# A change to a kernel

A Trainium2 kernel in raw Bass. Each change is traced through the code before it is run; then its result is given, and at the end why.

## The inputs

The reference program's inputs, by name, type and shape:

~~~text
L0_attn_x: float32 [8, 512, 256]
L0_attn_w_down_q: float32 [128, 256]
L0_attn_w_down_kv: float32 [128, 256]
L0_attn_w_up_q: float32 [1024, 128]
L0_attn_w_up_k: float32 [1024, 128]
L0_attn_w_up_v: float32 [1024, 128]
L0_attn_w_out: float32 [256, 1024]
L0_attn_ln_scale: float32 [256]
L0_attn_ln_bias: float32 [256]
L0_ffn_w1: float32 [1024, 256]
L0_ffn_b1: float32 [1024]
L0_ffn_w2: float32 [256, 1024]
L0_ffn_b2: float32 [256]
L1_attn_Wq: float32 [256, 256]
L1_attn_Wk: float32 [256, 256]
L1_attn_Wv: float32 [256, 256]
L1_attn_Wo: float32 [256, 256]
L1_ffn_Wg: float32 [256, 8]
L1_ffn_bg: float32 [8]
L1_ffn_W1: float32 [8, 256, 1024]
L1_ffn_b1: float32 [8, 1024]
L1_ffn_W2: float32 [8, 1024, 256]
L1_ffn_b2: float32 [8, 256]
~~~

## The kernel

This version passes the check below. Parts that the changes do not touch are left out, as marked.

~~~python
from contextlib import ExitStack
import numpy as np
import concourse.bass as bass
from concourse import mybir
F32 = mybir.dt.float32
F32R = mybir.dt.float32r
ALU = mybir.AluOpType
ACT = mybir.ActivationFunctionType
AX = mybir.AxisListType
P = 128
B, S, D = 8, 512, 256
T = B * S
NT = S // P
KC = D // P
H0, DH = 16, 64
NP = H0 // 2
FF = 1024
MC = FF // P
H1, DE = 16, 16
NE = 8
TT = T // P
TILE = 256
TB = TILE // P
# ... lines 24 to 30 stand in the diff
PE, DVE, ACTE, POOL = range(WORKERS)
class Stage:
    def __init__(self, nc, ctx, name):
        self.nc, self.ctx, self.name = nc, ctx, name
# ... lines 35 to 37 left out
    def sb(self, name, shape, dt=F32):
        return self.ctx.enter_context(self.nc.sbuf_tensor(f"{self.name}_{name}", shape, dt))
    def bank(self, name, shape=(P, 512)):
        return self.ctx.enter_context(self.nc.psum_tensor(f"{self.name}_{name}", list(shape), F32))
    def lasting(self, name):
        return self.ctx.enter_context(self.nc.semaphore(f"{self.name}_{name}"))
    def sem(self, name):
        s = self.lasting(name)
        self.cleared.append(s)
        return s
    def meet(self, eng, worker):
        eng.sem_inc(self.arrived, 1)
        eng.wait_ge(self.go[worker], 1)
        eng.sem_clear(self.go[worker])
    def lead(self, eng, workers=WORKERS):
        eng.wait_ge(self.arrived, workers)
        for s in self.cleared:
            eng.sem_clear(s)
        eng.sem_clear(self.arrived)
        for go in self.go[:workers]:
            eng.sem_inc(go, 1)
def product(nc, out, l_hi, l_lo, r_hi, r_lo, start, stop, **kw):
    nc.tensor.matmul(out, l_lo, r_hi, start=start, stop=False, **kw)
    nc.tensor.matmul(out, l_hi, r_lo, start=False, stop=False, **kw)
    return nc.tensor.matmul(out, l_hi, r_hi, start=False, stop=stop, **kw)
def layer_norm(nc, dve, x, out, stats, mean_var, var_eps, std, rstd, shift, ready, done, root_done):
    sem, n = done
# ... lines 65 to 71 left out
    nc.vector.tensor_scalar(var_eps, mean_var[:, :, 1], EPS, None, ALU.add).then_inc(sem, 1)
# ... lines 73 to 78 left out
    for t in range(tiles):
        nc.vector.tensor_scalar(out[:, t, :], x[:, t, :], rstd[:, t:t + 1], shift[:, t:t + 1],
                                ALU.mult, ALU.add).then_inc(sem, 1)
# ... lines 82 to 88 left out
def stage_f(nc, x, w1_rows, w1_t, w2_t, b1, b2, wd_t, ln_sb, ident_d, part, latents):
    with ExitStack() as ctx:
        st = Stage(nc, ctx, "f")
        sb, bank, sem = st.sb, st.bank, st.sem
        ident = sb("ident", [P, P])
        ones = sb("ones", [P, P])
        b1_c = sb("b1_c", [P, MC])
        b2_row = sb("b2_row", [P, D])
# ... lines 97 to 112 left out
        xT_hi = sb("xT_hi", [P, KC, S], F32R)
# ... lines 114 to 127 left out
        pU = [bank(f"pU{i}") for i in range(3)]
        pY = [bank(f"pY{i}", (P, 2, D)) for i in range(2)]
        loaded = st.lasting("loaded")
        ident_in = st.lasting("ident_in")
# ... lines 132 to 156 left out
        y_done = sem("y_done")
# ... lines 158 to 160 left out
        with nc.Block() as block:
            @block.sync
            def _(sp):
                def one(sp, b, more):
                    sp.wait_ge(stored, 16)
                    sp.sem_clear(stored)
                    sp.sem_inc(out_free, 1)
# ... lines 168 to 173 left out
                    sp.dma_start(tokens(part, b), out[:]).then_inc(stored, 16)
# ... lines 175 to 177 left out
                sp.dma_start(ident[:], ident_d).then_inc(ident_in, 16)
# ... lines 179 to 181 left out
                sp.dma_start(b1_c[:], b1).then_inc(loaded, 16)
                sp.dma_start(b2_row[:], b2).then_inc(loaded, 16)
# ... lines 184 to 186 left out
                sp.sem_inc(stored, 16)
# ... lines 188 to 194 left out
            def _(pool):
# ... lines 196 to 199 left out
                nc.gpsimd.tensor_tensor(wd_lo[:], wd[:], wd_hi[:], ALU.subtract).then_inc(wd_split, 1)
                st.meet(pool, POOL)
                with pool.Fori(0, B) as b:
                    nc.gpsimd.tensor_tensor(base[:], x_t[:], xn[:], ALU.add).then_inc(base_done, 1)
                    for c in range(KC):
# ... lines 205 to 207 left out
                        nc.gpsimd.tensor_tensor(hT_lo[:, c, :], hT[:, c, :], hT_hi[:, c, :],
                                                ALU.subtract).then_inc(hT_split, 1)
                    pool.wait_ge(base_done, 1)
                    for t in range(NT):
                        nc.gpsimd.tensor_tensor(base[:, t, :], base[:, t, :], b2_row[:],
                                                ALU.add).then_inc(base_done, 1)
# ... lines 214 to 316 left out
            def _(pe):
# ... lines 318 to 323 left out
                def one(more):
# ... lines 325 to 335 left out
                    for i in range(2):
                        for c in range(KC):
                            cols = slice((2 * c + i) * P, (2 * c + i + 1) * P)
# ... lines 339 to 375 left out
GROUP = 4
def stage_a(nc, wq_t, wk_t, wv_t, wo_t, rope_c, rope_s, neg_blocks_d, ident_d, part, latents, inverses, x1):
    with ExitStack() as ctx:
        st = Stage(nc, ctx, "a")
        sb, sem = st.sb, st.lasting
        ident = sb("ident", [P, P])
        neg_blocks = sb("neg_blocks", [P, NT, P])
        ones = sb("ones", [P, P], F32R)
        row_of = sb("row_of", [P, GROUP, DH])
# ... lines 385 to 388 left out
        w_hi = {n: sb(f"w{n}_hi", [P, f], F32R) for n, (_, f) in names.items()}
        w_lo = {n: sb(f"w{n}_lo", [P, f], F32R) for n, (_, f) in names.items()}
# ... lines 391 to 393 left out
        w_split = sem("w_split")
# ... lines 395 to 418 left out
        with ExitStack() as ctx2:
            raw = {n: ctx2.enter_context(nc.sbuf_tensor(f"a_raw_{n}", [P, f], F32)) for n, (_, f) in names.items()}
# ... lines 421 to 453 left out
        RQ = 2
# ... lines 455 to 469 left out
        def number(*what):
            rounds[what] = len(rounds)
# ... lines 472 to 509 left out
        with nc.Block() as block:
# ... lines 511 to 561 left out
            def _(pe):
# ... lines 563 to 567 left out
                def queries_and_keys(u):
# ... lines 569 to 571 left out
                    cols = slice(P * p, P * p + P)
# ... lines 573 to 576 left out
                def values(b, half, i):
                    pair, done = begin("values", b, half, i)
                    pe.wait_ge(latents_in, 16 * (b + 1))
                    cols = slice(half * 512, half * 512 + 512)
                    for j in range(2):
                        ts = slice((2 * i + j) * P, (2 * i + j + 1) * P)
# ... lines 583 to 585 left out
                def scores(u, t):
                    pair, done = begin("max", u, t)
                    pe.wait_ge(qk_hi_done, u + 1)
                    for h in range(2):
                        rows = slice(64 * h, 64 * h + 64)
# ... lines 591 to 598 left out
                def shifted(u, t):
# ... lines 600 to 605 left out
                    hi, lo = qk_hi[:, u % RQ, :, :], qk_lo[:, u % RQ, :, :]
                    for i, (k, q) in enumerate(((lo, hi), (hi, lo), (hi, hi))):
                        for h in range(2):
                            rows = slice(64 * h, 64 * h + 64)
# ... lines 610 to 612 left out
                    for h in range(2):
                        rows = slice(64 * h, 64 * h + 64)
# ... lines 615 to 637 left out
                def project_out(b, t):
                    pair, done = begin("out", b, t)
                    pe.wait_ge(norm_done, NP // 2 * (b + 1))
                    ts = slice(t * P, (t + 1) * P)
# ... lines 642 to 678 left out
            def _(dve):
# ... lines 680 to 697 left out
                def invert(g, half):
                    cols = slice(half * S // 2, (half + 1) * S // 2)
# ... lines 700 to 702 left out
                    nc.vector.reciprocal(inv[:, cols], pD[:, cols]).then_inc(inv_done, 1)
# ... lines 704 to 710 left out
                def add_out(b, t):
                    pair, read = wait_filled(dve, "out", b, t)
                    dve.wait_ge(part_in, 16 * (b + 1))
                    nc.vector.tensor_tensor(x_t[:, t, :], pair[:, 0, 0:D], x_t[:, t, :], ALU.add).then_inc(read, 1)
# ... lines 715 to 743 left out
            def _(act):
                def qk_high(u):
# ... lines 746 to 748 left out
                    nc.scalar.copy(qk_hi[:, u % RQ, :, :], by_cos[:, u % 2, :, :]).then_inc(qk_hi_done, 1)
                def values(b, half, i):
# ... lines 751 to 758 left out
                    act.sem_inc(read, 1)
                def take_values(u):
# ... lines 761 to 763 left out
                    nc.scalar.copy(att[:, u % RA, :], pA[:]).then_inc(att_out, 1)
# ... lines 765 to 784 left out
            def _(pool):
                def rope(u):
                    pool.wait_ge(swapped_in, 64 * (u + 1))
                    wait_read(pool, "qk", u)
                    nc.gpsimd.tensor_tensor(by_cos[:, u % 2, :, :], by_cos[:, u % 2, :, :], swapped[:],
                                            ALU.add).then_inc(rope_done, 1)
                def qk_low(u):
# ... lines 792 to 794 left out
                    nc.gpsimd.tensor_tensor(qk_lo[:, u % RQ, :, :], by_cos[:, u % 2, :, :], qk_hi[:, u % RQ, :, :],
                                            ALU.subtract).then_inc(qk_lo_done, 1)
                def add_up(u, t):
# ... lines 798 to 804 left out
                    nc.gpsimd.tensor_tensor(total[:, u % 2, :, :], before, pr[:, n % RP, :, :],
                                            ALU.add).then_inc(summed, 1)
# ... lines 807 to 819 left out
NC1 = KC
VG = D + NE
CL = 32
def stage_b(nc, wq_t, wk_t, wvg_t, wo_t, bg, own2_d, causal_d, blocks_d, before_d, ident_d,
            lower_d, ids_d, starts_d, thresholds_d, weights, x1, out, dens, invs, rows, dispatch):
# ... lines 825 to 831 stand in the diff
        before = sb("before", [P, NE, NE])
        bg_row = sb("bg_row", [P, NE])
        wo = sb("wo", [P, 4, D])
        names = {"q": (wq_t, KC * D), "k": (wk_t, KC * D), "v": (wvg_t, KC * VG)}
        w_hi = {n: sb(f"w{n}_hi", [P, f], F32R) for n, (_, f) in names.items()}
        w_lo = {n: sb(f"w{n}_lo", [P, f], F32R) for n, (_, f) in names.items()}
        raw = {n: sb(f"raw_{n}", [P, f]) for n, (_, f) in names.items()}
# ... lines 839 to 843 left out
        small = sb("small", [P, 4, NT])
        xT_hi = sb("xT_hi", [P, KC, S], F32R)
        xT_lo = sb("xT_lo", [P, KC, S], F32R)
# ... lines 847 to 856 stand in the diff
        den = sb("den", [P, 64])
        inv_rows = sb("inv_rows", [P, 4, S])
        lg = sb("lg", [P, NT, NE])
# ... lines 860 to 864 left out
        rank = sb("rank", [P, NT, NE])
# ... lines 866 to 874 left out
        slots = sb("slots", [P, 2, NT], mybir.dt.int32)
        pad = sb("pad", [P, TB, DW])
        thresholds = sb("thresholds", [P, NE, MAX_TRIPS - 1])
# ... lines 878 to 884 stand in the diff
        pS = st.bank("pS", (P, NC1, 8, CL))
        loaded = sem("loaded")
        w_split = sem("w_split")
# ... lines 888 to 904 left out
        o_done = sem("o_done")
# ... lines 906 to 913 left out
        gate_exp = sem("gate_exp")
        prior_step = sem("prior_step")
        slot_step = sem("slot_step")
# ... lines 917 to 922 stand in the diff
        def number(*what):
            rounds[what] = len(rounds)
        def number_slot(b, t):
            for c in range(NC1):
                if t < 3:
                    number("xqk"[t], b, c)
            if t == 3:
                for i in range(NT):
                    number("v", b, i)
                for c in range(NC1):
                    number("k_nat", b, c)
        for t in range(NT):
# ... lines 935 to 944 stand in the diff
        def wait_filled(eng, *what):
            n = rounds[what]
            eng.wait_ge(round_done[n % 2], n // 2 + 1)
            return pG[n % 2], round_read[n % 2]
        def wait_read(eng, *what):
            n = rounds[what]
            eng.wait_ge(round_read[n % 2], n // 2 + 1)
        with nc.Block() as block:
            @block.sync
            def _(sp):
# ... lines 955 to 958 left out
                def invert(b):
# ... lines 960 to 965 left out
                    sp.wait_ge(inv_out, 16 * (b + 1))
                    if b >= 1:
                        sp.wait_ge(norm_done, NT * b)
# ... lines 969 to 974 stand in the diff
                load(0)
                for n, (src, _) in names.items():
                    sp.dma_start(raw[n][:], src).then_inc(loaded, 16)
                for dst, src in ((ident, ident_d), (own2, own2_d), (causal, causal_d), (blocks, blocks_d),
                                 (before, before_d), (bg_row, bg), (wo, wo_t), (lower, lower_d), (ids, ids_d),
# ... lines 980 to 1000 stand in the diff
            def _(pe):
                def begin(*what):
                    n = rounds[what]
# ... lines 1004 to 1012 left out
                def project(w, b, out_c):
                    bank, done = begin(w, b, out_c)
                    wait_read(pe, "x", b, NC1 - 1)
                    for c in range(KC):
                        cols = slice(c * D + out_c * P, c * D + (out_c + 1) * P)
# ... lines 1018 to 1020 left out
                def values(b, t):
                    bank, done = begin("v", b, t)
                    ts = slice(t * P, (t + 1) * P)
                    for c in range(KC):
                        cols = slice(c * VG, (c + 1) * VG)
# ... lines 1026 to 1034 left out
                def scores(b, t):
                    n = NT * b + t
                    ts = slice(t * P, (t + 1) * P)
                    for c in range(NC1):
                        if t == 0:
                            wait_read(pe, "k", b, c)
                            pe.wait_ge(q_own_done, 2 * (NC1 * b + c + 1))
                        if n >= 1:
                            pe.wait_ge(masked, n)
                        for i in range(4):
                            rows = slice(32 * i, 32 * i + 32)
# ... lines 1046 to 1073 left out
                def weigh(b, t):
# ... lines 1075 to 1086 left out
                    last.then_inc(o_done, 1)
# ... lines 1088 to 1094 left out
                def rank(b):
                    bank, done = begin("rank", b)
                    pe.wait_ge(prior_step, (NT + 1) * (b + 1))
                    nc.tensor.matmul(bank[:, 0:NT * NE], lower[:], sel[:], start=True, stop=False)
                    nc.tensor.matmul(bank[:, 0:NT * NE], ones[:], prior[:, 0:NT, :], start=False, stop=True)
                    nc.tensor.matmul(bank[:, NT * NE:(NT + 1) * NE], ones[:], prior[:, NT, :], start=True,
                                     stop=True).then_inc(done, 1)
# ... lines 1102 to 1116 left out
                for b in range(B + 1):
                    for t in range(NT):
                        if b < B:
                            scores(b, t)
                            if t >= 1:
# ... lines 1122 to 1131 stand in the diff
                            for i in (2 * t - 4, 2 * t - 3):
                                project_out(b - 1, i)
            @block.vector
            def _(dve):
                def norm(b):
                    dve.wait_ge(x_in[b % RX], 16 * (b // RX + 1))
                    if b >= 2:
                        dve.wait_ge(sent[b % 2], 32 * NT * (b // 2))
                        wait_read(dve, "x", b - 2, NC1 - 1)
                    layer_norm(nc, dve, x_t[:, b % RX, :, :], xm[:, b % 2, :, 0:D], stats, mean_var, small[:, 0, :],
                               small[:, 1, :], small[:, 2, :], small[:, 3, :], None, (ln_step, LN_ALL * b), (root, b + 1))
                def x_low(b, c):
                    bank, read = wait_filled(dve, "x", b, c)
                    dve.wait_ge(xT_hi_done, NC1 * b + c + 1)
                    nc.vector.tensor_tensor(xT_lo[:, c, :], bank[:], xT_hi[:, c, :], ALU.subtract).then_inc(read, 1)
                def feature(w, b, c):
                    bank, read = wait_filled(dve, w, b, c)
                    dve.wait_ge(ex_done, 2 * NC1 * b + NC1 * (w == "k") + c + 1)
                    if b >= 2:
                        dve.wait_ge(o_done, NT * (b - 1))
                    nc.vector.scalar_tensor_tensor(out=(qT if w == "q" else kT)[:, b % 2, c, :], in0=bank[:], scalar=0.0,
                                                   in1=ex[:, c, :], op0=ALU.max, op1=ALU.add).then_inc(read, 1)
                def mask(b, t):
                    n = NT * b + t
                    if n >= 2:
                        dve.wait_ge(o_done, n - 1)
# ... lines 1158 to 1161 left out
                def take_state(b, t):
                    n = (NT - 1) * b + t
                    dve.wait_ge(state_done, n + 1)
                    if t == 0 and b >= 1:
                        dve.wait_ge(o_done, NT * (b - 1) + 2)
# ... lines 1167 to 1179 left out
                def normalise(b, t):
                    dve.wait_ge(inv_in, 64 * (b + 1))
                    ts = slice(t * P, (t + 1) * P)
                    nc.vector.tensor_tensor(o[:, b % 2, :, ts], o[:, b % 2, :, ts], inv_rows[:, :, ts],
                                            ALU.mult).then_inc(norm_done, 1)
                def add_out(b, t):
                    bank, read = wait_filled(dve, "out", b, t)
                    nc.vector.tensor_tensor(x_t[:, b % RX, t, :], bank[:, 0:D], x_t[:, b % RX, t, :],
                                            ALU.add).then_inc(read, 1)
                def over(m, shape):
                    return m[:].unsqueeze(2).to_broadcast(shape)
                def choose(b):
# ... lines 1192 to 1216 left out
                    step(9, nc.vector.tensor_tensor(more[:], more[:], same[:], ALU.add))
                    step(10, nc.vector.tensor_reduce(rank[:].rearrange("p t e -> p (t e)"), more[:], AX.X, ALU.add))
                    step(11, nc.vector.tensor_scalar(first[:], rank[:], 0.5, None, ALU.is_lt))
                    step(12, nc.vector.tensor_scalar(sel[:], rank[:], 1.5, None, ALU.is_lt))
                def count_tiles():
                    wait_read(dve, "rank", B - 1)
                    nc.vector.tensor_copy(counts[:], ranks[:, NT, :]).then_inc(counted, 1)
                    nc.vector.tensor_tensor(above[:], ranks[:, NT, :].unsqueeze(2).to_broadcast([P, NE, MAX_TRIPS - 1]),
                                            thresholds[:], ALU.is_gt).then_inc(counted, 1)
                    dve.wait_ge(counted, 2)
# ... lines 1227 to 1232 stand in the diff
                            x_low(b, c)
                        elif t < 3:
                            feature("xqk"[t], b, c)
                    if t == 3:
                        choose(b)
                norm(0)
                for i, n in enumerate(names):
                    dve.wait_ge(w_split, i + 1)
                    nc.vector.tensor_tensor(w_lo[n][:], raw[n][:], w_hi[n][:], ALU.subtract).then_inc(w_lo_done, 1)
# ... lines 1242 to 1244 left out
                for b in range(B + 1):
                    for t in range(NT):
# ... lines 1247 to 1250 left out
                        if b >= 1:
                            if t == 1:
                                invert(b - 1)
                            if t == 2:
                                for i in range(NT):
# ... lines 1256 to 1262 stand in the diff
                                add_out(b - 1, i)
                    if b + 2 < B:
                        norm(b + 2)
            @block.scalar
            def _(act):
# ... lines 1268 to 1270 left out
                def x_high(b, c):
# ... lines 1272 to 1274 left out
                    nc.scalar.copy(xT_hi[:, c, :], bank[:]).then_inc(xT_hi_done, 1)
# ... lines 1276 to 1285 left out
                def values(b, t):
                    bank, read = wait_filled(act, "v", b, t)
                    if b >= 2:
                        act.wait_ge(o_done, NT * (b - 1))
# ... lines 1290 to 1292 left out
                    nc.scalar.copy(v[:, b % 2, t, :, 0:DE], bank[:, 0:D].rearrange("p (h d) -> p h d", d=DE)).then_inc(read, 1)
# ... lines 1294 to 1302 left out
                def take_out(b, t):
                    act.wait_ge(o_done, NT * b + t + 1)
                    if b >= 2 and t == 0:
                        wait_filled(act, "out", b - 2, NT - 1)
                    nc.scalar.copy(o[:, b % 2, :, t * P:(t + 1) * P], pO[:]).then_inc(o_out, 1)
                def take_ranks(b):
                    bank, read = wait_filled(act, "rank", b)
                    if b >= 1:
                        act.wait_ge(slot_step, SLOT * b)
                    nc.scalar.copy(ranks[:], bank[:, 0:(NT + 1) * NE].rearrange("p (t e) -> p t e", e=NE)).then_inc(read, 1)
                def make(b, t):
# ... lines 1314 to 1318 left out
                    if t == 3:
                        for i in range(NT):
                            values(b, i)
                        for c in range(NC1):
# ... lines 1323 to 1326 left out
                for n in names:
                    nc.scalar.copy(w_hi[n][:], raw[n][:]).then_inc(w_split, 1)
                act.wait_ge(fills, 2)
                for t in range(NT):
                    make(0, t)
# ... lines 1332 to 1344 stand in the diff
                    nc.gpsimd.memset(dst[:], value).then_inc(fills, 1)
                nc.gpsimd.memset(xm[:, :, :, D:DW], 0.0).then_inc(fills, 1)
                pool.wait_ge(fills, 5)
                pool.wait_ge(loaded, 16 * (len(names) + 11))
                def own_queries(b):
                    for c in range(NC1):
# ... lines 1351 to 1356 left out
                def add_state(b, t):
                    pool.wait_ge(state_out, (NT - 1) * b + t + 1)
                    if b >= 1:
                        pool.wait_ge(o_done, NT * (b - 1) + t + 2)
                    if t == 2:
                        pool.wait_ge(state_sum, (NT - 2) * b + 1)
                    nc.gpsimd.tensor_tensor(state[:, t, :, :, :], state[:, t - 1, :, :, :], part[:],
                                            ALU.add).then_inc(state_sum, 1)
                def add_chosen(b):
                    pool.wait_ge(gate_step, GATE * (b + 1))
                    if b >= 1:
                        wait_read(pool, "rank", b - 1)
# ... lines 1369 to 1371 left out
                    for t in range(NT):
                        pool.wait_ge(prior_step, (NT + 1) * b + t + 1)
                        nc.gpsimd.tensor_tensor(prior[:, t + 1, :], prior[:, t, :], sel[:, t, :], ALU.add).then_inc(prior_step, 1)
                def find_slots(b):
                    wait_read(pool, "rank", b)
# ... lines 1377 to 1392 left out
                def send(b):
                    for t in range(NT):
                        for i in range(2):
                            pool.indirect_dma_start(out=rows, out_offset=bass.IndirectOffsetOnAxis(ap=slots[:, i, t:t + 1], axis=0),
                                                    in_=xm[:, b % 2, t, :], in_offset=None).then_inc(sent[b % 2], 16)
                nc.gpsimd.tensor_scalar(pad[:, :, D:D + 1], ids[:, 0:TB].unsqueeze(2), float(T), None, ALU.add).then_inc(fills, 1)
                pool.wait_ge(fills, 6)
                own_queries(0)
                for b in range(B):
                    add_chosen(b)
# ... lines 1403 to 1431 stand in the diff
        xT_lo = sb("xT_lo", [P, KC, TILE], F32R)
        h = sb("h", [P, RH, TILE])
        h_hi = sb("h_hi", [P, RH, TILE], F32R)
        h_lo = sb("h_lo", [P, RH, TILE], F32R)
        y = sb("y", [P, TB, D])
        ids_f = sb("ids_f", [P, TB])
        ids = sb("ids", [P, TB], mybir.dt.int32)
# ... lines 1439 to 1449 stand in the diff
        xT_done = sem("xT_done")
        xT_hi_done = sem("xT_hi_done")
        xT_lo_done = sem("xT_lo_done")
        up_done = [sem(f"up_done{i}") for i in range(RH)]
        relu_done = [sem(f"relu_done{i}") for i in range(RH)]
        h_lo_done = [sem(f"h_lo_done{i}") for i in range(RH)]
        down_done = sem("down_done")
        y_done = sem("y_done")
        y_free = sem("y_free")
        y_sent = sem("y_sent")
        ids_in = sem("ids_in")
        ids_done = sem("ids_done")
        def tiles_of(eng, e):
# ... lines 1463 to 1468 stand in the diff
        with nc.Block() as block:
            @block.sync
            def _(sp):
# ... lines 1472 to 1486 stand in the diff
            @block.tensor
            def _(pe):
                def transposes():
                    seen(pe, x_in, 16)
                    for c in range(KC):
                        for t in range(TB):
                            last = nc.tensor.transpose(pX[c][:, t * P:(t + 1) * P], x_t[:, t, c * P:(c + 1) * P], ident[:])
# ... lines 1494 to 1519 stand in the diff
                            up(w, m)
                            if m >= LAG:
                                down(w, m - LAG)
                            if m == MC - 3:
                                transposes()
                        for m in range(MC - LAG, MC):
                            down(w, m)
            @block.scalar
            def _(act):
                def x_high():
                    for c in range(KC):
                        act.wait_ge(xT_done, c + 1)
# ... lines 1532 to 1549 stand in the diff
                def x_low():
                    for c in range(KC):
                        dve.wait_ge(xT_hi_done, c + 1)
                        if c == KC - 1:
# ... lines 1554 to 1567 stand in the diff
                            nc.vector.tensor_tensor(h_lo[:, m % RH, :], h[:, m % RH, :], h_hi[:, m % RH, :],
                                                    ALU.subtract).then_inc(h_lo_done[m % RH], 1)
                        x_low()
                        seen(dve, y_free, 1)
                        for t in range(TB):
# ... lines 1573 to 1594 stand in the diff
                    seen(pool, ids_done, 1)
                    for t in range(TB):
                        if t == TB - 1:
# ... lines 1598 to 1613 stand in the diff
    c, s = np.cos(freqs), np.sin(freqs)
    return (np.ascontiguousarray(np.concatenate([c, c, c, c])).astype(np.float32),
            np.ascontiguousarray(np.concatenate([s, -s, s, -s])).astype(np.float32))
def neg_blocks():
    m = np.zeros((P, NT, P), np.float32)
# ... lines 1619 to 1629 left out
def lay_out(a):
    even, odd = np.arange(0, DH, 2), np.arange(1, DH, 2)
    rows = (DH * np.arange(H0)[:, None] + np.concatenate([even, odd])[None]).ravel()
# ... lines 1633 to 1635 left out
    return {
# ... lines 1637 to 1652 left out
        "l1_wq": by_chunk(a["L1_attn_Wq"].T),
        "l1_wk": by_chunk(a["L1_attn_Wk"].T),
        "l1_wvg": by_chunk(np.concatenate([a["L1_attn_Wv"].T, a["L1_ffn_Wg"]], 1)),
        "l1_wo": by_group(a["L1_attn_Wo"].T),
        "bg": np.broadcast_to(a["L1_ffn_bg"], (P, NE)),
        "own2_d": np.repeat(np.tile(np.eye(2, dtype=np.float32), (4, 1)), DE, axis=0),
        "causal_d": np.triu(np.ones((P, P), np.float32)),
# ... lines 1660 to 1668 stand in the diff
        "lower_d": np.triu(np.ones((P, P), np.float32), 1),
        "before_d": np.broadcast_to(np.tril(np.ones((NE, NE)), -1).astype(np.float32), (P, NE, NE)),
# ... lines 1671 to 1678 stand in the diff
    def of(names):
        return [aps[n] for n in names.split()]
    stage_f(nc, *of("x w1_rows w1_t w2_t b1 b2 wd_t ln_sb ident_d part latents"))
    stage_a(nc, *of("wq_t wk_t wv_t wo_t rope_c rope_s neg_blocks ident_d part latents inverses x1"))
    with ExitStack() as ctx:
# ... lines 1684 to 1690 stand in the diff
    arrays = {n: np.ascontiguousarray(v) for n, v in lay_out({k: np.asarray(v) for k, v in inputs.items()}).items()}
    nc = bacc.Bacc("TRN2", target_bir_lowering=False, num_devices=1)
    aps = {n: nc.dram_tensor(f"in_{n}", a.shape, F32, kind="ExternalInput").ap() for n, a in arrays.items()}
    for n, shape in SCRATCH.items():
        aps[n] = nc.dram_tensor(f"mid_{n}", shape, F32, kind="Internal").ap()
    aps["out"] = nc.dram_tensor("out_x", (T + TILE, D), F32, kind="ExternalOutput").ap()
    program(nc, aps)
    result = run_bass_kernel_spmd(nc, [{f"in_{n}": a for n, a in arrays.items()}], core_ids=[0])
    return result.results[0]["out_x"][:T].reshape(B, S, D)
~~~

## The check

Each version is built for the chip and then run in the instruction-level simulator with its race detector on. The run must end, and the outputs must be finite and agree with the reference within bounds. A version can fail by a data race, a semaphore race, a deadlock, NaN or inf, wrong values, a read of memory that it has not written, or a refusal by the build. The simulator fills memory that was never written with NaN and refuses most reads of bytes that still belong to an earlier tile.

## Change 1, to the kernel above

~~~diff
--- before.py
+++ after.py
@@ -24,7 +24,9 @@
 MAX_TRIPS = T // TILE
 CAP = T + TILE
 DW = D + 16
-WIDE = 2 * KC * FF + MC + D
+WIDE = 2 * KC * FF
+CHUNKS = 4
+CHUNK = WIDE // CHUNKS
 EPS = 1e-5
 SCALE = 1.0 / 8.0
 WORKERS = 4
@@ -825,7 +827,7 @@
     with ExitStack() as ctx:
         st = Stage(nc, ctx, "b")
         sb, sem = st.sb, st.lasting
-        ident = sb("ident", [P, P])
+        ident = dispatch.ident
         own2 = sb("own2", [P, 2])
         causal = sb("causal", [P, P])
         blocks = sb("blocks", [P, 8, CL])
@@ -847,10 +849,10 @@
         ex = sb("ex", [P, NC1, S])
         qT = sb("qT", [P, 2, NC1, S])
         kT = sb("kT", [P, 2, NC1, S])
-        q_own = sb("q_own", [P, 2, NC1, 2, S])
+        q_own = dispatch.own
         k_nat = sb("k_nat", [P, 2, NT - 1, D])
         v = sb("v", [P, 2, NT, H1, CL])
-        a = sb("a", [P, 2, 4, NC1, 2, P])
+        a = dispatch.scores
         state = sb("state", [P, NT - 1, NC1, 8, CL])
         part = sb("part", [P, NC1, 8, CL])
         o = sb("o", [P, 2, 4, S])
@@ -878,7 +880,7 @@
         above = sb("above", [P, NE, MAX_TRIPS - 1])
         n_trips = sb("n_trips", [P, NE])
         counts = sb("counts", [P, NE], mybir.dt.int32)
-        trips = dispatch.trips
+        trips, rest = dispatch.trips, dispatch.rest
         pG = [st.bank(f"pG{i}") for i in range(2)]
         pA = st.bank("pA", (P, 4, S))
         pO = st.bank("pO", (P, 4, P))
@@ -917,6 +919,9 @@
         sent = [sem(f"sent{i}") for i in range(2)]
         counted = sem("counted")
         padded = sem("padded")
+        dispatched = sem("dispatched")
+        first_hi = sem("first_hi")
+        first_lo = sem("first_lo")
         stored = [sem(f"stored{i}") for i in range(RX)]
         GATE, SLOT = 12, 9
         rounds = {}
@@ -935,10 +940,10 @@
             number_slot(0, t)
         for b in range(B + 1):
             for t in range(NT):
+                if b < B and t == 2:
+                    number("rank", b)
                 if b + 1 < B:
                     number_slot(b + 1, t)
-                if b < B and t == 1:
-                    number("rank", b)
                 if b >= 1 and t >= 2:
                     for i in (2 * t - 4, 2 * t - 3):
                         number("out", b - 1, i)
@@ -969,6 +974,13 @@
                     for j in range(4):
                         sp.dma_start(inv_rows[32 * j:32 * j + 16, :, :].rearrange("p g q -> p (g q)"),
                                      invs[b % 2, j:j + 1, :].to_broadcast([16, 4 * S])).then_inc(inv_in, 16)
+                def end_experts():
+                    sp.wait_ge(counted, 5)
+                    sp.dma_start(out[T:T + TILE, :].rearrange("(t p) d -> p t d", p=P), pad[:, :, 0:D]).then_inc(padded, 16)
+                    for e in range(NE):
+                        count = sp.value_load(counts[0:1, e:e + 1], min_val=0, max_val=T)
+                        sp.dma_start(rows[bass.ds(count + e * CAP, TILE), :].rearrange("(t p) d -> p t d", p=P),
+                                     pad[:]).then_inc(padded, 16)
                 def store(b):
                     wait_read(sp, "out", b, NT - 1)
                     sp.dma_start(tokens(out, b), x_t[:, b % RX, :, :]).then_inc(stored[b % RX], 16)
@@ -980,21 +992,17 @@
                                  (starts, starts_d), (thresholds, thresholds_d)):
                     sp.dma_start(dst[:], src).then_inc(loaded, 16)
                 load(1)
-                sp.dma_start(dispatch.raw[:], weights[0:P, :]).then_inc(padded, 16)
+                sp.dma_start(dispatch.raw[:], weights[0:P, :]).then_inc(dispatched, 16)
                 for b in range(B + 1):
                     if b + 2 < B:
                         load(b + 2)
                     if b >= 1:
                         invert(b - 1)
+                        if b == B:
+                            end_experts()
                         store(b - 1)
-                    if b == B - 1:
-                        sp.wait_ge(counted, 4)
-                        sp.dma_start(out[T:T + TILE, :].rearrange("(t p) d -> p t d", p=P), pad[:, :, 0:D]).then_inc(padded, 16)
-                        for e in range(NE):
-                            count = sp.value_load(counts[0:1, e:e + 1], min_val=0, max_val=T)
-                            sp.dma_start(rows[bass.ds(count + e * CAP, TILE), :].rearrange("(t p) d -> p t d", p=P),
-                                         pad[:]).then_inc(padded, 16)
-                sp.wait_ge(padded, 16 * (NE + 2))
+                sp.wait_ge(dispatched, 16)
+                sp.wait_ge(padded, 16 * (NE + 1))
                 for i in range(RX):
                     sp.wait_ge(stored[i], 16 * B // RX)
             @block.tensor
@@ -1122,10 +1130,10 @@
                                 from_state(b, t)
                             if t < NT - 1:
                                 update_state(b, t)
+                        if b < B and t == 2:
+                            rank(b)
                         if b + 1 < B:
                             make(b + 1, t)
-                        if b < B and t == 1:
-                            rank(b)
                         if b < B:
                             weigh(b, t)
                         if b >= 1 and t >= 2:
@@ -1227,6 +1235,7 @@
                     nc.vector.tensor_reduce(n_trips[:], above[:], AX.X, ALU.add).then_inc(counted, 1)
                     dve.wait_ge(counted, 3)
                     nc.vector.tensor_scalar(trips[:], n_trips[:], 1.0, None, ALU.add).then_inc(counted, 1)
+                    nc.vector.tensor_scalar(rest[:], n_trips[:], 1.0, float(CHUNKS - 1), ALU.add, ALU.min).then_inc(counted, 1)
                 def make(b, t):
                     for c in range(NC1):
                         if t == 0:
@@ -1256,7 +1265,7 @@
                                     normalise(b - 1, i)
                         if b + 1 < B:
                             make(b + 1, t)
-                        if b == B - 1 and t == 2:
+                        if b == B - 1 and t == 3:
                             count_tiles()
                         if b >= 1 and t >= 2:
                             for i in (2 * t - 4, 2 * t - 3):
@@ -1332,13 +1341,18 @@
                 norm_root(1)
                 for b in range(B):
                     for t in range(NT):
+                        if t == 2:
+                            take_ranks(b)
                         if b + 1 < B:
                             make(b + 1, t)
-                        if t == 1:
-                            take_ranks(b)
                         take_out(b, t)
                     if b + 2 < B:
                         norm_root(b + 2)
+                act.wait_ge(o_done, NT * B)
+                act.wait_ge(dispatched, 16)
+                for i in range(CHUNKS):
+                    part_ = slice(i * CHUNK, (i + 1) * CHUNK)
+                    nc.scalar.copy(dispatch.w_hi[:, part_], dispatch.raw[:, part_]).then_inc(first_hi, 1)
             @block.gpsimd
             def _(pool):
                 for dst, value in ((v, 1.0), (inv_rows, 0.0), (ones, 1.0), (pad, 0.0)):
@@ -1403,29 +1417,28 @@
                     add_state(b, 1)
                     if b + 1 < B:
                         own_queries(b + 1)
+                    add_state(b, 2)
                     find_slots(b)
-                    add_state(b, 2)
                     send(b)
+                for i in range(CHUNKS):
+                    part_ = slice(i * CHUNK, (i + 1) * CHUNK)
+                    pool.wait_ge(first_hi, i + 1)
+                    nc.gpsimd.tensor_tensor(dispatch.w_lo[:, part_], dispatch.raw[:, part_], dispatch.w_hi[:, part_],
+                                            ALU.subtract).then_inc(first_lo, 1)
+                pool.wait_ge(first_lo, CHUNKS)
                 for i in range(2):
                     pool.wait_ge(sent[i], 32 * NT * (B // 2))
-def stage_c(nc, weights, ident_d, rows, out, dispatch):
+def stage_c(nc, weights, b1, b2, rows, out, dispatch):
     with ExitStack() as ctx:
         st = Stage(nc, ctx, "c")
         sb, sem = st.sb, st.lasting
-        trips = dispatch.trips
-        raw = [dispatch.raw, sb("raw", [P, WIDE])]
-        ident = sb("ident", [P, P])
-        w1_hi = [sb(f"w1_hi{i}", [P, KC, FF], F32R) for i in range(2)]
-        w1_lo = [sb(f"w1_lo{i}", [P, KC, FF], F32R) for i in range(2)]
-        w2_hi = [sb(f"w2_hi{i}", [P, MC, D], F32R) for i in range(2)]
-        w2_lo = [sb(f"w2_lo{i}", [P, MC, D], F32R) for i in range(2)]
-        b1_c = [sb(f"b1_c{i}", [P, MC]) for i in range(2)]
-        b2_row = [sb(f"b2_row{i}", [P, D]) for i in range(2)]
-        parts = ((0, KC * FF), (KC * FF, 2 * KC * FF), (2 * KC * FF, 2 * KC * FF + MC), (2 * KC * FF + MC, WIDE))
-        raw1 = [r[:, slice(*parts[0])].rearrange("p (c f) -> p c f", f=FF) for r in raw]
-        raw2 = [r[:, slice(*parts[1])].rearrange("p (m d) -> p m d", d=D) for r in raw]
-        raw_b1 = [r[:, slice(*parts[2])] for r in raw]
-        raw_b2 = [r[:, slice(*parts[3])] for r in raw]
+        ident, trips, rest = dispatch.ident, dispatch.trips, dispatch.rest
+        RW = 3
+        w_hi = [dispatch.w_hi] + [sb(f"w_hi{i}", [P, WIDE], F32R) for i in range(1, RW)]
+        w_lo = [dispatch.w_lo] + [sb(f"w_lo{i}", [P, WIDE], F32R) for i in range(1, RW)]
+        raw = [dispatch.raw] + [sb(f"raw{i}", [P, WIDE]) for i in range(1, RW)]
+        b1_c = sb("b1_c", [P, NE, MC])
+        b2_row = sb("b2_row", [P, NE, D])
         RH, LAG = 4, 3
         x_t = sb("x_t", [P, TB, DW])
         xT_hi = sb("xT_hi", [P, KC, TILE], F32R)
@@ -1439,11 +1452,10 @@
         pX = [st.bank(f"pX{c}", (P, TILE)) for c in range(KC)]
         pU = [st.bank(f"pU{i}", (P, TILE)) for i in range(RH)]
         pY = [st.bank(f"pY{t}", (P, D)) for t in range(TB)]
-        ident_in = sem("ident_in")
-        first_hi = sem("first_hi")
-        first_lo = sem("first_lo")
-        raw_in = [sem(f"raw_in{i}") for i in range(2)]
-        w_split = sem("w_split")
+        b1_in = sem("b1_in")
+        b2_in = sem("b2_in")
+        raw_in = [sem(f"raw_in{i}") for i in range(RW)]
+        w_step = sem("w_step")
         splits = sem("splits")
         x_in = sem("x_in")
         x_free = sem("x_free")
@@ -1463,6 +1475,8 @@
             return eng.value_load(trips[0:1, e:e + 1], min_val=1, max_val=MAX_TRIPS)
         def row_of(e, i):
             return nc.s_assert_le(i, MAX_TRIPS - 1) * TILE + e * CAP
+        def load_weights(eng, e):
+            eng.dma_start(raw[e % RW][:], weights[e * P:(e + 1) * P, :]).then_inc(raw_in[e % RW], 16)
         def seen(eng, s, n):
             eng.wait_ge(s, n)
             eng.sem_clear(s)
@@ -1472,15 +1486,13 @@
                 def load(at):
                     seen(sp, x_free, 1)
                     sp.dma_start(x_t[:], rows[bass.ds(at, TILE), :].rearrange("(t p) d -> p t d", p=P)).then_inc(x_in, 16)
-                def load_weights(e):
-                    if e >= 2:
-                        sp.wait_ge(splits, e - 1)
-                    sp.dma_start(raw[e % 2][:], weights[e * P:(e + 1) * P, :]).then_inc(raw_in[e % 2], 16)
-                sp.dma_start(ident[:], ident_d).then_inc(ident_in, 16)
+                sp.dma_start(b1_c[:], b1).then_inc(b1_in, 16)
                 sp.sem_inc(x_free, 1)
                 for e in range(NE):
-                    if e + 1 < NE:
-                        load_weights(e + 1)
+                    if e >= 1 and e + 2 < NE:
+                        if e >= 2:
+                            sp.wait_ge(splits, e - 1)
+                        load_weights(sp, e + 2)
                     with sp.Fori(0, tiles_of(sp, e)) as i:
                         load(row_of(e, i))
                 load(0)
@@ -1494,26 +1506,24 @@
                         last.then_inc(xT_done, 1)
                 def up(w, m):
                     for c in range(KC):
-                        cols = slice(m * P, (m + 1) * P)
-                        last = product(nc, pU[m % RH][:], w1_hi[w][:, c, cols], w1_lo[w][:, c, cols], xT_hi[:, c, :],
+                        last = product(nc, pU[m % RH][:], w_hi[w][:, c * FF + m * P:c * FF + (m + 1) * P],
+                                       w_lo[w][:, c * FF + m * P:c * FF + (m + 1) * P], xT_hi[:, c, :],
                                        xT_lo[:, c, :], c == 0, c == KC - 1)
                     last.then_inc(up_done[m % RH], 1)
                 def down(w, m):
                     seen(pe, h_lo_done[m % RH], 1)
+                    cols = slice(KC * FF + m * D, KC * FF + (m + 1) * D)
                     for t in range(TB):
                         ts = slice(t * P, (t + 1) * P)
-                        last = product(nc, pY[t][:], h_hi[:, m % RH, ts], h_lo[:, m % RH, ts], w2_hi[w][:, m, :],
-                                       w2_lo[w][:, m, :], m == 0, m == MC - 1)
+                        last = product(nc, pY[t][:], h_hi[:, m % RH, ts], h_lo[:, m % RH, ts], w_hi[w][:, cols],
+                                       w_lo[w][:, cols], m == 0, m == MC - 1)
                         if m == MC - 1:
                             last.then_inc(down_done, 1)
-                pe.wait_ge(ident_in, 16)
                 transposes()
                 for e in range(NE):
-                    w = e % 2
+                    w = e % RW
                     if e:
                         pe.wait_ge(splits, e)
-                    else:
-                        pe.wait_ge(first_lo, 2)
                     with pe.Fori(0, tiles_of(pe, e)):
                         seen(pe, xT_lo_done, KC)
                         for m in range(MC):
@@ -1532,18 +1542,18 @@
                         nc.scalar.copy(xT_hi[:, c, :], pX[c][:]).then_inc(xT_hi_done, 1)
                     act.sem_clear(xT_done)
                     act.sem_inc(x_free, 1)
-                nc.scalar.copy(w1_hi[0][:], raw1[0]).then_inc(first_hi, 1)
                 x_high()
-                for dst, src in ((w2_hi[0], raw2[0]), (b1_c[0], raw_b1[0]), (b2_row[0], raw_b2[0])):
-                    nc.scalar.copy(dst[:], src).then_inc(first_hi, 1)
+                load_weights(nc.scalar, 1)
+                act.dma_start(b2_row[:], b2).then_inc(b2_in, 16)
+                load_weights(nc.scalar, 2)
+                act.wait_ge(b1_in, 16)
                 for e in range(NE):
-                    w = e % 2
                     with act.Fori(0, tiles_of(act, e)):
                         for m in range(MC):
                             seen(act, up_done[m % RH], 1)
                             for dst in (h, h_hi):
                                 nc.scalar.activation(dst[:, m % RH, :], pU[m % RH][:], ACT.Relu,
-                                                     bias=b1_c[w][:, m:m + 1]).then_inc(relu_done[m % RH], 1)
+                                                     bias=b1_c[:, e, m:m + 1]).then_inc(relu_done[m % RH], 1)
                         x_high()
             @block.vector
             def _(dve):
@@ -1554,14 +1564,10 @@
                             dve.sem_clear(xT_hi_done)
                         nc.vector.tensor_tensor(xT_lo[:, c, :], pX[c][:], xT_hi[:, c, :],
                                                 ALU.subtract).then_inc(xT_lo_done, 1)
-                dve.wait_ge(first_hi, 1)
-                nc.vector.tensor_tensor(w1_lo[0][:], raw1[0], w1_hi[0][:], ALU.subtract).then_inc(first_lo, 1)
                 x_low()
-                dve.wait_ge(first_hi, 4)
-                nc.vector.tensor_tensor(w2_lo[0][:], raw2[0], w2_hi[0][:], ALU.subtract).then_inc(first_lo, 1)
                 dve.sem_inc(y_free, 1)
+                dve.wait_ge(b2_in, 16)
                 for e in range(NE):
-                    w = e % 2
                     with dve.Fori(0, tiles_of(dve, e)):
                         for m in range(MC):
                             seen(dve, relu_done[m % RH], 2)
@@ -1573,22 +1579,22 @@
                             dve.wait_ge(down_done, t + 1)
                             if t == TB - 1:
                                 dve.sem_clear(down_done)
-                            nc.vector.tensor_tensor(y[:, t, :], pY[t][:], b2_row[w][:], ALU.add).then_inc(y_done, 1)
+                            nc.vector.tensor_tensor(y[:, t, :], pY[t][:], b2_row[:, e, :], ALU.add).then_inc(y_done, 1)
             @block.gpsimd
             def _(pool):
-                def split(e):
-                    w = e % 2
-                    pool.wait_ge(raw_in[w], 16 * ((e + 1) // 2))
-                    for dst, src in ((b1_c, raw_b1), (b2_row, raw_b2), (w1_hi, raw1), (w2_hi, raw2)):
-                        nc.gpsimd.tensor_copy(dst[w][:], src[w]).then_inc(w_split, 1)
-                    pool.wait_ge(w_split, 4)
-                    for dst, src, hi in ((w1_lo, raw1, w1_hi), (w2_lo, raw2, w2_hi)):
-                        nc.gpsimd.tensor_tensor(dst[w][:], src[w], hi[w][:], ALU.subtract).then_inc(w_split, 1)
-                    seen(pool, w_split, 6)
-                    pool.sem_inc(splits, 1)
-                def send(at):
+                def split_high(e, at):
+                    w, part = e % RW, bass.ds(at, CHUNK)
+                    nc.gpsimd.tensor_copy(w_hi[w][:, part], raw[w][:, part]).then_inc(w_step, 1)
+                def split_low(e, at):
+                    w, part = e % RW, bass.ds(at, CHUNK)
+                    seen(pool, w_step, 1)
+                    nc.gpsimd.tensor_tensor(w_lo[w][:, part], raw[w][:, part], w_hi[w][:, part],
+                                            ALU.subtract).then_inc(w_step, 1)
+                    seen(pool, w_step, 1)
+                def load_ids(at):
                     pool.dma_start(ids_f[:], rows[bass.ds(at, TILE), D:D + 1].rearrange("(t p) o -> p (t o)", p=P),
                                    allow_slow_non_contiguous=True).then_inc(ids_in, 16)
+                def send():
                     pool.wait_ge(ids_in, 16)
                     pool.wait_ge(y_done, 1)
                     nc.gpsimd.tensor_copy(ids[:], ids_f[:]).then_inc(ids_done, 1)
@@ -1598,16 +1604,35 @@
                             seen(pool, y_done, TB)
                         pool.indirect_dma_start(out=out, out_offset=bass.IndirectOffsetOnAxis(ap=ids[:, t:t + 1], axis=0),
                                                 in_=y[:, t, :], in_offset=None, compute_op=ALU.add).then_inc(y_sent, 16)
+                def settle():
                     pool.wait_ge(y_sent, 16 * TB)
                     for s in (ids_in, y_sent):
                         pool.dma_reset(range(s.num, s.num + 1))
                         pool.sem_clear(s)
                     pool.sem_inc(y_free, 1)
                 for e in range(NE):
-                    if e + 1 < NE:
-                        split(e + 1)
+                    ahead = e + 2 < NE
+                    if e == 0:
+                        pool.wait_ge(raw_in[1], 16)
+                        for c in range(CHUNKS):
+                            split_high(1, c * CHUNK)
+                            split_low(1, c * CHUNK)
+                        pool.sem_inc(splits, 1)
+                    if ahead:
+                        pool.wait_ge(raw_in[(e + 2) % RW], 16 * (1 + (e + 2) // RW - ((e + 2) % RW == 0)))
                     with pool.Fori(0, tiles_of(pool, e)) as i:
-                        send(row_of(e, i))
+                        load_ids(row_of(e, i))
+                        if ahead:
+                            split_high(e + 2, (i % CHUNKS) * CHUNK)
+                        send()
+                        if ahead:
+                            split_low(e + 2, (i % CHUNKS) * CHUNK)
+                        settle()
+                    if ahead:
+                        with pool.Fori(pool.value_load(rest[0:1, e:e + 1], min_val=1, max_val=CHUNKS - 1), CHUNKS) as i:
+                            split_high(e + 2, i * CHUNK)
+                            split_low(e + 2, i * CHUNK)
+                        pool.sem_inc(splits, 1)
 def rope_tables():
     inv_freq = 1.0 / 10000.0 ** (np.arange(0, DH, 2, dtype=np.float32) / DH)
     freqs = np.outer(np.arange(S, dtype=np.float32), inv_freq)[:, (2 * np.arange(32)) % 32].T
@@ -1660,9 +1685,9 @@
         "blocks_d": np.repeat(np.repeat(np.eye(8, dtype=np.float32), DE, axis=0)[:, :, None], CL, axis=2),
         "weights": np.concatenate([
             a["L1_ffn_W1"].reshape(NE, KC, P, FF).transpose(0, 2, 1, 3).reshape(NE, P, -1),
-            a["L1_ffn_W2"].reshape(NE, MC, P, D).transpose(0, 2, 1, 3).reshape(NE, P, -1),
-            a["L1_ffn_b1"].reshape(NE, MC, P).transpose(0, 2, 1),
-            np.broadcast_to(a["L1_ffn_b2"][:, None, :], (NE, P, D))], 2).reshape(NE * P, WIDE),
+            a["L1_ffn_W2"].reshape(NE, MC, P, D).transpose(0, 2, 1, 3).reshape(NE, P, -1)], 2).reshape(NE * P, WIDE),
+        "e_b1": a["L1_ffn_b1"].reshape(NE, MC, P).transpose(2, 0, 1),
+        "e_b2": np.broadcast_to(a["L1_ffn_b2"], (P, NE, D)),
         "ids": np.arange(T, dtype=np.float32).reshape(TT, P).T,
         "starts": np.broadcast_to(CAP * np.arange(NE, dtype=np.float32), (P, NT, NE)),
         "thresholds": np.broadcast_to(TILE * np.arange(1, MAX_TRIPS, dtype=np.float32), (P, NE, MAX_TRIPS - 1)),
@@ -1671,8 +1696,17 @@
     }
 class Dispatch:
     def __init__(self, nc, ctx):
-        self.trips = ctx.enter_context(nc.sbuf_tensor("d_trips", [P, NE], mybir.dt.int32))
-        self.raw = ctx.enter_context(nc.sbuf_tensor("d_raw", [P, WIDE], F32))
+        def sb(name, shape, dt=F32):
+            return ctx.enter_context(nc.sbuf_tensor(f"d_{name}", shape, dt))
+        self.ident = sb("ident", [P, P])
+        self.trips = sb("trips", [P, NE], mybir.dt.int32)
+        self.rest = sb("rest", [P, NE], mybir.dt.int32)
+        self.raw = sb("raw", [P, WIDE])
+        with ExitStack() as early:
+            self.scores = early.enter_context(nc.sbuf_tensor("d_scores", [P, 2, 4, NC1, 2, P], F32))
+            self.own = early.enter_context(nc.sbuf_tensor("d_own", [P, 2, NC1, 2, S], F32))
+        self.w_hi = sb("w_hi", [P, WIDE], F32R)
+        self.w_lo = sb("w_lo", [P, WIDE], F32R)
 SCRATCH = {"part": (T, D), "x1": (T + S, D), "latents": ((B + 1) * P, 4 * S), "inverses": (2, 2, GROUP, S),
            "dens": (2, 4, 4 * S), "invs": (2, 4, 4 * S), "rows": (NE * CAP, DW)}
 def program(nc, aps):
@@ -1684,7 +1718,7 @@
         dispatch = Dispatch(nc, ctx)
         stage_b(nc, *of("l1_wq l1_wk l1_wvg l1_wo bg own2_d causal_d blocks_d before_d ident_d lower_d ids starts "
                         "thresholds weights x1 out dens invs rows"), dispatch)
-        stage_c(nc, *of("weights ident_d rows out"), dispatch)
+        stage_c(nc, *of("weights e_b1 e_b2 rows out"), dispatch)
 def kernel(**inputs):
     import concourse.bacc as bacc
     from concourse.bass_utils import run_bass_kernel_spmd
~~~

### Trace

1. Hunks in order.
- Constants: `WIDE` becomes 4096, and `CHUNK` is 1024.
- Stage b takes `ident`, `q_own`, `a` and `rest` from `Dispatch`, and adds `dispatched`, `first_hi`, `first_lo`.
- The rank round moves from t == 1 to before slot t == 2, in the numbering, PE and ACT.
- SP's pad writes move to b == B and wait `counted` 5; DVE adds `rest`, and `count_tiles` moves to t == 3.
- ACT and Pool split expert 0 at the end of stage b; `add_state(b, 2)` goes before `find_slots(b)`.
- Stage c has three weight slots, resident biases, and a chunked split inside Pool's tile loop.
- Host arrays gain `e_b1`, `e_b2`; `Dispatch` overlays `w_hi`/`w_lo` on `scores`/`own`.

2. Overlay sizes. `scores` is 2·4·2·2·128 = 4096 elements, 16384 bytes. `own` is 2·2·2·512 = 4096, 16384 bytes. `w_hi` and `w_lo` are 16384 each. After `early` closes they cover exactly the freed 32768 bytes, and stage b's tensors come after them. No tensor that stage b itself allocates falls under `w_lo`.

3. Can ACT overwrite `a` while it is read? ACT runs `act.wait_ge(o_done, NT * B)`, and `weigh` increments `o_done` by its last matmul. The Trainium skill's TensorE page says matmuls complete in program order, so all `scores` reads of `q_own` and all `weigh` reads of `a` are over. DVE's mask writes precede the weigh that consumed them. Pool's `w_lo` writes follow `first_hi`, hence the same wait. `raw` is covered by `dispatched` 16, and Pool drains `first_lo` to 4.

4. Rank rounds. At t = 2 the list is rank(b), k(b+1,0), k(b+1,1), out(b-1,0), out(b-1,1). PE issues `rank(b)`, `make(b + 1, t)`, `weigh`, then `project_out`: the same order. ACT has `take_ranks(b)` before `make`. At b = 7 the order is rank, out, out; no slot follows. Bank parity comes from `rounds`, so it stays consistent.

5. Does Pool's new order close a cycle? `add_state(b, 2)` waits `state_out` 3b+3, thus PE's `update_state(b, 2)`, issued in slot 2 before `rank(b)`. The state copy on DVE must precede any DVE wait on `find_slots(b)`. The calls in lines 1247 to 1250 and the waits in `choose` are left out. The printed DVE waits that depend on `send(b)` are in `norm(b + 2)`, after all four slots. `take_ranks(b)` wants `slot_step` 9b, from the previous batch, and `rank(b)` wants `prior_step` from `add_chosen(b)`, ahead of both. The printed lines show no cycle.

6. `count_tiles`: counts and above give 2, n_trips 3, trips 4, rest 5. `rest` reads `n_trips` after the wait for 3. SP waits 5. At b = 7, t = 3, the rank round was issued by PE at t = 2 and copied by ACT at t = 2, so DVE is not blocked. `padded` receives 1 + 8 DMAs, 144 = 16·9, and the weight DMA moved to `dispatched`. The pad rows end before row count + e·CAP + 256, at most (e+1)·CAP.

7. Stage c space: nine 16384-byte buffers are 147456. Biases 8448, x_t 2176, xT 4096, h group 12288, y 2048 and about 600 for the rest give near 177 KB, far under 208 KiB.

8. Raw slots. ACT loads 1 and 2 into slots 1 and 2. SP at e = 1 loads 3 into slot 0, last read in stage b. At e = 2, `splits` 1 (split of 1 over) permits 4 into slot 1. At e = 3, 2 permits 5 into slot 2. At e = 4, 3 permits 6; at e = 5, 4 permits 7. Pool's waits: e = 0, raw_in[2] 16; e = 1, raw_in[0] 16·(1+1-1) = 16; e = 2, raw_in[1] 32; e = 3, raw_in[2] 32; e = 4, raw_in[0] 16·(1+2-1) = 32; e = 5, raw_in[1] 48. Each equals the loads issued, and no two loads on one semaphore are in flight together.

9. Are weight slots overwritten early? In loop e Pool writes slot (e+2) % 3 = (e-1) % 3, which PE read for expert e-1. Pool's last `send` of e-1 did `seen(pool, y_done, TB)`; DVE's final y followed `down_done` 2, whose matmul is PE's last use of that slot. The ordering holds. At e = 1, slot 0 is overwritten after expert 0's last tile.

10. `splits`: one for expert 1 before the first tile, then one each after loops 0 to 5, total 7. PE waits e: 2 comes after Pool's loop 0, 7 after loop 5. Could SP hold PE up? At e = 5 SP waits `splits` 4, given after Pool's loop 2, whose tiles are already fed. At e = 3 it waits 2, after loop 0. Neither needs SP to move first.

11. Chunk coverage. Trips 1: chunk 0 in the loop, `rest` = 1, so 1, 2, 3 follow. Trips 3: 0, 1, 2, then 3. Trips 4 or more: all four, then 3 again, with identical data and no reader before `splits`. With trips 16 the tile loop writes each chunk four times; raw e+2 stays in place throughout.

12. `w_step`: the copy raises it to 1, `split_low` waits and clears, the subtraction raises it, and it is waited and cleared again. Only Pool touches it. In between, `send` uses `ids_in`, `y_done`, `ids_done`, separate semaphores. `settle` resets only `ids_in` and `y_sent`, both complete: `ids_in` was waited at 16 in `send`, `y_sent` at 32.

13. Operands. Pool works SBUF to SBUF, legal. Slices `bass.ds((i % 4) * 1024, 1024)` end at 4096 at most. The second loop has a register start and constant end 4; with i at most 3 it ends at 4096. Whether the builder takes a register start, and bounds i by 3, is not shown; `row_of` needs `s_assert_le` for its register end. This is a residual build risk, not a finding.

14. Biases. `e_b1` is (P, NE, MC), read `[:, e, m:m+1]` after `b1_in` 16 on ACT. `e_b2` is (P, NE, D), read by DVE after `b2_in` 16. `w_hi` columns c·1024 + m·128 match `[KC, FF]`; 2048 + m·256 match `[MC, D]`. `ident` is loaded in stage b's list, and `stage_c` reads it in the later block. Both new names are in `lay_out` and in the call strings.

15. Weighing. No printed line gives a fault. The riskiest new access is the overlay write of `w_hi` over `a`, closed by `act.wait_ge(o_done, NT * B)`; next is slot (e-1) % 3, closed by `seen(pool, y_done, TB)`. What remains is the builder's handling of the register-started loop and the hidden DVE order. The forecast is a pass.

Verdict before the run: it passes the check (chance of passing: 80 in 100).

### Result

The version passed the check. It also gave the right result on a Trainium2 chip.

## Why change 1 passed

A near version produced NaN or inf:

~~~text
NonfiniteError: mid_rows has 55 nan elements, 21.484375%
~~~

From that version to this one (the hunks that bear on the fault; 2 others are left out):

~~~diff
--- before.py
+++ after.py
@@ -1606,27 +1605,32 @@
                         pool.indirect_dma_start(out=out, out_offset=bass.IndirectOffsetOnAxis(ap=ids[:, t:t + 1], axis=0),
                                                 in_=y[:, t, :], in_offset=None, compute_op=ALU.add).then_inc(y_sent, 16)
+                def settle():
+                    pool.wait_ge(y_sent, 16 * TB)
+                    for s in (ids_in, y_sent):
+                        pool.dma_reset(range(s.num, s.num + 1))
+                        pool.sem_clear(s)
+                    pool.sem_inc(y_free, 1)
                 for e in range(NE):
                     ahead = e + 2 < NE
-                    load_ids(e * CAP)
                     if e == 0:
                         pool.wait_ge(raw_in[1], 16)
                         for c in range(CHUNKS):
-                            split(1, c * CHUNK)
+                            split_high(1, c * CHUNK)
+                            split_low(1, c * CHUNK)
                         pool.sem_inc(splits, 1)
                     if ahead:
                         pool.wait_ge(raw_in[(e + 2) % RW], 16 * (1 + (e + 2) // RW - ((e + 2) % RW == 0)))
-                    settle(ids_in, 16)
                     with pool.Fori(0, tiles_of(pool, e)) as i:
+                        load_ids(row_of(e, i))
+                        if ahead:
+                            split_high(e + 2, (i % CHUNKS) * CHUNK)
                         send()
-                        load_ids(row_of(e, i) + TILE)
                         if ahead:
-                            split(e + 2, (i % CHUNKS) * CHUNK)
-                        pool.wait_ge(y_sent, 16 * TB)
-                        settle(ids_in, 16)
-                        settle(y_sent, 16 * TB)
-                        pool.sem_inc(y_free, 1)
+                            split_low(e + 2, (i % CHUNKS) * CHUNK)
+                        settle()
                     if ahead:
                         with pool.Fori(pool.value_load(rest[0:1, e:e + 1], min_val=1, max_val=CHUNKS - 1), CHUNKS) as i:
-                            split(e + 2, i * CHUNK)
+                            split_high(e + 2, i * CHUNK)
+                            split_low(e + 2, i * CHUNK)
                         pool.sem_inc(splits, 1)
 def rope_tables():
~~~

The easiest place to break is the id read, which this change pulls out of `send(at)` into `load_ids`. Expert e's region of `rows` is written only up to count + 256: scattered tokens, then `pad` at `bass.ds(count + e * CAP, TILE)`. `n_trips` counts thresholds 256, 512, … below count, so for count above 0 trips × 256 is count rounded up to a multiple of 256, and at count 0 there is one trip. The last tile therefore ends at or below count + 256, with equality only at count 0.

`load_ids(row_of(e, i))` keeps each read inside a tile that the loop processes, and the pad covers its tail.

The near version called `load_ids(row_of(e, i) + TILE)` on every trip. On the last it read rows from trips × 256 to trips × 256 + 256, one tile past the work. Rows from count + 256 on were never written, and the simulator fills such memory with NaN. The message fits: 55 / 256 = 21.484375%, one id column of `TILE` rows, so likely a count 55 below a multiple of 256. It does not name the expert or the instruction. The rule comes from the code and the check; the message confirms it. The reordered splits do not explain a NaN in `mid_rows`.

The trace in hindsight. The forecast was right. Steps 3, 8, 9, 10 and 11 decided it: overlay, slot reuse and chunk coverage recount correctly. The trace did not ask which rows `load_ids` reads against which were written; step 6 bounded only the highest pad row, and step 15 ranked other accesses as riskiest. Step 5 rested partly on left-out DVE lines and step 13 on unseen builder behaviour. The pass settles both doubts for this version: the order does not deadlock in this run, and the build accepts the register-started loop.

To carry over. When a load in a tile loop is split out or moved ahead, compare the rows its last trip reads with the rows actually written, padding included, since one tile past a data-dependent count may never be written.
